# Channel cross-attention followed by a sign-weight gated feed-forward block

A Trainium2 kernel in raw Bass, and a series of changes to it. Each change is traced through the code, then its result is given.

The kernel works on four batches: it projects the context to `qkt`, takes a softmax over a 512 by 512 energy, and adds the product with the normalised `x` back into `xs`. During attention passes 1 to 3 and just after them, ACT takes signs of the three weight matrices, PE transposes them, ACT copies them into `w1t`, `w2t` and `w3t`, and DVE sums their absolute values for `scales`. The feed-forward part then runs over 16 row tiles of four chunks each: `up`, Silu gating, int8 group quantisation, a transpose, a split into `hid_hi` by ACT and `hid_lo` by DVE, and `down` into `DOWN_BANK`. SP, ACT, PE, DVE and GpSimd each run their own program, and counting semaphores order them. The feed-forward tiles take over the SBUF space that `early.close()` releases.

## The inputs

The reference program's inputs, by name, type and shape:

~~~text
x: float32 [4, 512, 512]
ctx_1024: float32 [4, 512, 256]
L0_xattn_Wq: float32 [128, 256]
L0_xattn_bq: float32 [128]
L0_xattn_Wk: float32 [128, 256]
L0_xattn_bk: float32 [128]
L0_ffn_w1: float32 [2048, 512]
L0_ffn_w2: float32 [2048, 512]
L0_ffn_w3: float32 [512, 2048]
~~~

## The kernel

This version passes the check below.

~~~python
from contextlib import ExitStack
import concourse.bass as bass
from concourse import mybir
ALU = mybir.AluOpType
ACT = mybir.ActivationFunctionType
AX = mybir.AxisListType
F32 = mybir.dt.float32
F32R = mybir.dt.float32r
I8 = mybir.dt.int8
BF16 = mybir.dt.bfloat16
P = 128
GROUP = 64
QB = 127.0
EPS = 1e-5
def xattn_ffn(nc, x, ctx_in, wq, bq, wk, bk, w1, w2, w3, out):
    B, L, N = x.shape
    C = ctx_in.shape[2]
    D = wq.shape[0]
    F = w1.shape[0]
    M = N
    LT = L // P
    NT = N // P
    CT = C // P
    T = B * LT
    CH = 512
    NCH = F // CH
    KC = CH // P
    G = CH // GROUP
    FB = F // B
    FT = FB // P
    MB = M // B
    assert D == P and N == CH and FB == CH and MB == P and M == CH and NCH == 4 and LT == 4
    x_rows = x.rearrange("b (t p) n -> b p t n", p=P)
    ctx_rows = ctx_in.rearrange("b (t p) c -> b p t c", p=P)
    w1_dram = w1.rearrange("(b t p) k -> b p t k", b=B, p=P)
    w2_dram = w2.rearrange("(b t p) k -> b p t k", b=B, p=P)
    w3_dram = w3.rearrange("(b p) f -> b p f", b=B)
    out_rows = out.rearrange("b (t p) n -> (b t) p n", p=P)
    with ExitStack() as stack:
        def sb(name, shape, dt=F32, at=stack):
            return at.enter_context(nc.sbuf_tensor(name, shape, dt))
        def sem(name):
            return stack.enter_context(nc.semaphore(name))
        xs = sb("xs", [P, T, N])
        w1t = sb("w1t", [P, NT, F], F32R)
        w2t = sb("w2t", [P, NT, F], F32R)
        w3t = sb("w3t", [P, F // P, M], F32R)
        ident = sb("ident", [P, P])
        ident16 = sb("ident16", [P, P], BF16)
        mean_of_all = sb("mean_of_all", [P, P])
        abs_sums = sb("abs_sums", [P, 3, B])
        abs_sum = sb("abs_sum", [P, 3])
        scales = sb("scales", [P, 3])
        minus_half = sb("minus_half", [P, LT])
        stats = sb("stats", [P, LT, 6])
        mean_var = sb("mean_var", [P, LT, 2])
        var_eps = sb("var_eps", [P, LT])
        rstd = sb("rstd", [P, LT])
        wqk = sb("wqk", [P, 2, C])
        wqkt = sb("wqkt", [P, 2, CT, D])
        bqk = sb("bqk", [P, 2])
        ctxt = sb("ctxt", [P, CT, N])
        qkt = sb("qkt", [P, 2, N])
        nmax = sb("nmax", [P, NT])
        psum_row = sb("psum_row", [P, NT])
        inv_row = sb("inv_row", [P, NT])
        pt = sb("pt", [P, NT, N])
        xnt = sb("xnt", [P, NT, L])
        early = ExitStack()
        xn = sb("xn", [P, LT, N], at=early)
        probs = sb("probs", [P, NT, N], at=early)
        cs = sb("cs", [P, NT, C], at=early)
        w_rows = [sb(f"w_rows{i}", [P, F], at=early) for i in range(2)]
        w_sign = sb("w_sign", [P, 3, F], BF16, at=early)
        early.close()
        x1n = sb("x1n", [P, M])
        in_max = sb("in_max", [P, G])
        in_step = sb("in_step", [P, G])
        in_inv = sb("in_inv", [P, G])
        in_int = sb("in_int", [P, M], I8)
        in_deq = sb("in_deq", [P, M])
        in_hi = sb("in_hi", [P, 2, NT, P], F32R)
        in_lo = sb("in_lo", [P, 2, NT, P], F32R)
        silu = sb("silu", [P, 2, CH])
        hid_max = sb("hid_max", [P, G])
        hid_step = sb("hid_step", [P, G])
        hid_inv = sb("hid_inv", [P, G])
        hid = sb("hid", [P, 2, CH])
        hid_int = sb("hid_int", [P, CH], I8)
        hid_deq = sb("hid_deq", [P, 2, CH])
        hid_hi = sb("hid_hi", [P, 2, KC, P], F32R)
        hid_lo = sb("hid_lo", [P, 2, KC, P], F32R)
        outs = sb("outs", [P, 2, M])
        bank = [stack.enter_context(nc.psum_tensor(f"bank{i}", [P, CH], F32)) for i in range(8)]
        CTXT_BANK = [bank[0], bank[1]]
        SIGN_BANK = [bank[i] for i in (2, 5, 1, 4, 3, 2)]
        QK_BANK = [bank[7], bank[0]]
        ENERGY_BANK = [bank[6], bank[7], bank[0], bank[1]]
        VALUE_BANK = [bank[4], bank[3], bank[2], bank[5]]
        LAST_SIGN_BANK = [bank[i] for i in (2, 5, 1, 4, 6, 7)]
        LAST_VALUE_BANK = [bank[4], bank[3], bank[5], bank[4]]
        XNT_BANK = [bank[6], bank[7], bank[0], bank[1]]
        PT_BANK = [bank[4], bank[5], bank[6], bank[7]]
        UP_BANK = [[bank[0], bank[1]], [bank[2], bank[3]]]
        DOWN_BANK = [bank[4], bank[5]]
        TURN_BANK = [bank[6], bank[7]]
        ident_ready = sem("ident_ready")
        ident16_ready = sem("ident16_ready")
        consts_ready = sem("consts_ready")
        wqk_loaded = sem("wqk_loaded")
        bqk_loaded = sem("bqk_loaded")
        ctx_loaded = sem("ctx_loaded")
        x_loaded = sem("x_loaded")
        w_loaded = [sem(f"w{i + 1}_loaded") for i in range(3)]
        wqk_turned = sem("wqk_turned")
        wqkt_ready = sem("wqkt_ready")
        ctx_turned = sem("ctx_turned")
        ctxt_ready = sem("ctxt_ready")
        w_signed = sem("w_signed")
        w_turned = sem("w_turned")
        signs_ready = sem("signs_ready")
        abs_summed = sem("abs_summed")
        abs_total = sem("abs_total")
        scale_summed = sem("scale_summed")
        scales_ready = sem("scales_ready")
        qk_done = sem("qk_done")
        qkt_ready = sem("qkt_ready")
        energy_done = sem("energy_done")
        max_ready = sem("max_ready")
        exp_done = sem("exp_done")
        inv_ready = sem("inv_ready")
        probs_ready = sem("probs_ready")
        probs_turned = sem("probs_turned")
        pt_ready = sem("pt_ready")
        stats_ready = sem("stats_ready")
        mean_var_ready = sem("mean_var_ready")
        var_eps_ready = sem("var_eps_ready")
        rstd_ready = sem("rstd_ready")
        xn_ready = sem("xn_ready")
        xn_turned = sem("xn_turned")
        xnt_ready = sem("xnt_ready")
        values_done = sem("values_done")
        x1_ready = sem("x1_ready")
        up_done = sem("up_done")
        silu_done = sem("silu_done")
        hid_done = sem("hid_done")
        hid_max_done = sem("hid_max_done")
        hid_step_done = sem("hid_step_done")
        hid_inv_done = sem("hid_inv_done")
        hid_int_done = sem("hid_int_done")
        hid_deq_done = sem("hid_deq_done")
        hid_turned = sem("hid_turned")
        hid_hi_done = sem("hid_hi_done")
        hid_lo_done = sem("hid_lo_done")
        down_done = sem("down_done")
        in_stats_done = sem("in_stats_done")
        in_mean_var_done = sem("in_mean_var_done")
        in_var_eps_done = sem("in_var_eps_done")
        in_rstd_done = sem("in_rstd_done")
        x1n_done = sem("x1n_done")
        in_max_done = sem("in_max_done")
        in_step_done = sem("in_step_done")
        in_inv_done = sem("in_inv_done")
        in_int_done = sem("in_int_done")
        in_deq_done = sem("in_deq_done")
        in_turned = sem("in_turned")
        in_hi_done = sem("in_hi_done")
        in_lo_done = sem("in_lo_done")
        out_done = sem("out_done")
        out_stored = [sem(f"out_stored{i}") for i in range(2)]
        block = stack.enter_context(nc.Block())
        @block.sync
        def _(sp):
            def load_rows(b):
                if b > 0:
                    sp.wait_ge(ctx_turned, 2 * b)
                    sp.dma_start(cs[:], ctx_rows[b]).then_inc(ctx_loaded, 16)
                    sp.wait_ge(x_loaded, 16 * b)
                sp.dma_start(xs[:, LT * b:LT * b + LT, :], x_rows[b]).then_inc(x_loaded, 16)
            def load_weights(b, n):
                dst = w_rows[n % 2][:]
                if n < 2:
                    dst = dst.rearrange("p (t k) -> p t k", t=FT)
                before = 3 * b + (0, -1, 1)[n]
                if before > 0:
                    sp.wait_ge(w_signed, before)
                    sp.wait_ge(abs_summed, before)
                sp.dma_start(dst, (w1_dram, w2_dram, w3_dram)[n][b]).then_inc(w_loaded[n], 16)
            sp.dma_start(wqk[:, 0, :], wq).then_inc(wqk_loaded, 16)
            sp.dma_start(cs[:], ctx_rows[0]).then_inc(ctx_loaded, 16)
            load_rows(0)
            load_weights(0, 0)
            load_weights(0, 1)
            for b in range(1, B):
                load_rows(b)
                load_weights(b - 1, 2)
                load_weights(b, 1)
                load_weights(b, 0)
            load_weights(B - 1, 2)
            def store(i, first):
                for s in range(2):
                    if s == 0 and not first:
                        sp.wait_ge(out_stored[1], 16 * i)
                    sp.wait_ge(out_done, 2 * i + s + 1)
                    sp.dma_start(out_rows[2 * i + s], outs[:, s, :]).then_inc(out_stored[s], 16)
            store(0, True)
            with sp.Fori(1, T // 2) as i:
                store(i, False)
            for s in range(2):
                sp.wait_ge(out_stored[s], 16 * (T // 2))
        @block.gpsimd
        def _(pool):
            nc.gpsimd.memset(ident[:], 0.0).then_inc(ident_ready, 1)
            pool.wait_ge(ident_ready, 1)
            nc.gpsimd.affine_select(out=ident[:], in_=ident[:], compare_op=ALU.not_equal, fill=1.0, base=0,
                                    pattern=[[-1, P]], channel_multiplier=1).then_inc(ident_ready, 1)
            pool.wait_ge(ident_ready, 2)
            nc.gpsimd.tensor_copy(ident16[:], ident[:]).then_inc(ident16_ready, 1)
            nc.gpsimd.memset(mean_of_all[:], 1.0 / (F * M)).then_inc(consts_ready, 1)
            nc.gpsimd.memset(minus_half[:], -0.5).then_inc(consts_ready, 1)
            pool.wait_ge(consts_ready, 2)
            with pool.Fori(0, B) as b:
                pool.wait_ge(var_eps_ready, b + 1)
                nc.gpsimd.tensor_tensor(rstd[:], var_eps[:], minus_half[:], ALU.pow).then_inc(rstd_ready, 1)
            with pool.Fori(0, T) as t:
                pool.wait_ge(in_var_eps_done, t + 1)
                nc.gpsimd.tensor_tensor(rstd[:, 0:1], var_eps[:, 0:1], minus_half[:, 0:1],
                                        ALU.pow).then_inc(in_rstd_done, 1)
        @block.tensor
        def _(pe):
            def turn_weights(b, n, banks=SIGN_BANK):
                which, j = n // 2, n % 2
                dst = banks[n][:].bitcast(BF16)
                if j == 0:
                    pe.wait_ge(w_signed, 3 * b + n // 2 + 1)
                for i in range(2 * FT):
                    if which == 2:
                        col = (8 * j + i) * P
                    else:
                        col = (i % FT) * M + (2 * j + i // FT) * P
                    mm = nc.tensor.transpose(dst[:, i * P:(i + 1) * P], w_sign[:, which, col:col + P], ident16[:])
                mm.then_inc(w_turned, 1)
            def values(b, lt, banks):
                for nt in range(NT):
                    if lt == 0:
                        pe.wait_ge(pt_ready, 4 * b - 3 + nt)
                    mm = nc.tensor.matmul(banks[lt][:], xnt[:, nt, lt * P:(lt + 1) * P], pt[:, nt, :],
                                          start=(nt == 0), stop=(nt == NT - 1))
                mm.then_inc(values_done, 1)
            def attention(b, first):
                if not first:
                    pe.wait_ge(xnt_ready, 4 * b)
                pe.wait_ge(ctx_loaded, 16 * b + 16)
                for c in range(CT):
                    for nt in range(NT):
                        mm = nc.tensor.transpose(CTXT_BANK[c][:, nt * P:(nt + 1) * P],
                                                 cs[:, nt, c * P:(c + 1) * P], ident[:])
                    mm.then_inc(ctx_turned, 1)
                if not first:
                    values(b, 0, VALUE_BANK)
                pe.wait_ge(ctxt_ready, 2 * b + 2)
                for i in range(2):
                    for c in range(CT):
                        mm = nc.tensor.matmul(QK_BANK[i][:], wqkt[:, i, c, :], ctxt[:, c, :],
                                              start=(c == 0), stop=(c == CT - 1))
                    mm.then_inc(qk_done, 1)
                if not first:
                    pe.wait_ge(signs_ready, 6 * b - 6)
                    turn_weights(b - 1, 0)
                    values(b, 1, VALUE_BANK)
                    turn_weights(b - 1, 1)
                    turn_weights(b - 1, 2)
                pe.wait_ge(qkt_ready, 2 * b + 2)
                for mt in range(NT):
                    if mt == 3 and not first:
                        pe.wait_ge(signs_ready, 6 * b - 3)
                    nc.tensor.matmul(ENERGY_BANK[mt][:], qkt[:, 0, mt * P:(mt + 1) * P], qkt[:, 1, :],
                                     start=True, stop=True).then_inc(energy_done, 1)
                if not first:
                    pe.wait_ge(x1_ready, 4 * b - 3)
                    turn_weights(b - 1, 3)
                    values(b, 2, VALUE_BANK)
                    pe.wait_ge(x1_ready, 4 * b - 2)
                    turn_weights(b - 1, 4)
                    values(b, 3, VALUE_BANK)
                    pe.wait_ge(x1_ready, 4 * b - 1)
                    turn_weights(b - 1, 5)
                pe.wait_ge(xn_ready, 4 * b + 4)
                for nt in range(NT):
                    pe.wait_ge(exp_done, 4 * b + nt + 1)
                    for lt in range(LT):
                        mm = nc.tensor.transpose(XNT_BANK[nt][:, lt * P:(lt + 1) * P],
                                                 xn[:, lt, nt * P:(nt + 1) * P], ident[:])
                    mm.then_inc(xn_turned, 1)
                pe.wait_ge(probs_ready, 4 * b + 4)
                for nt in range(NT):
                    if nt == 0 and not first:
                        pe.wait_ge(signs_ready, 6 * b - 2)
                    if nt == 1 and not first:
                        pe.wait_ge(x1_ready, 4 * b)
                    if nt >= 2:
                        pe.wait_ge(xnt_ready, 4 * b + nt - 1)
                    for mt in range(NT):
                        mm = nc.tensor.transpose(PT_BANK[nt][:, mt * P:(mt + 1) * P],
                                                 probs[:, mt, nt * P:(nt + 1) * P], ident[:])
                    mm.then_inc(probs_turned, 1)
            def turn_input(t, slot, n):
                pe.wait_ge(in_deq_done, t + 1)
                for k in range(NT):
                    mm = nc.tensor.transpose(TURN_BANK[n % 2][:, k * P:(k + 1) * P],
                                             in_deq[:, k * P:(k + 1) * P], ident[:])
                mm.then_inc(in_turned, 1)
            def up(i, s, first):
                slot = s // 4
                if s % 4 == 0:
                    pe.wait_ge(in_lo_done, 2 * i + slot + 1)
                if not first or s >= 2:
                    pe.wait_ge(hid_done, 8 * i + s - 1)
                for k in range(NT):
                    if k == NT // 2 and not (first and s < 2):
                        turn_hidden(8 * i + s - 2, (s - 2) % 8, first)
                    for part in (in_hi, in_lo):
                        for y, w in ((0, w1t), (1, w2t)):
                            mm = nc.tensor.matmul(UP_BANK[s % 2][y][:], part[:, slot, k, :],
                                                  w[:, k, (s % 4) * CH:(s % 4 + 1) * CH],
                                                  start=(k == 0 and part is in_hi),
                                                  stop=(k == NT - 1 and part is in_lo))
                mm.then_inc(up_done, 1)
            def turn_hidden(c, s, first):
                pe.wait_ge(hid_deq_done, c + 1)
                if s % 4 == 2:
                    pe.wait_ge(hid_lo_done, c)
                if first and s == 0:
                    pe.wait_ge(signs_ready, 6 * B)
                n = 5 * (s // 4) + (3, 4, 6, 7)[s % 4]
                for k in range(KC):
                    mm = nc.tensor.transpose(TURN_BANK[n % 2][:, k * P:(k + 1) * P],
                                             hid_deq[:, s % 2, k * P:(k + 1) * P], ident[:])
                mm.then_inc(hid_turned, 1)
            def down(c, s, tile, first):
                pe.wait_ge(hid_hi_done, c + 1)
                if s == 0 and first:
                    pe.wait_ge(x1_ready, T)
                elif s % 4 == 0 and not first:
                    pe.wait_ge(out_done, tile - 1)
                n = 0
                for part in (hid_hi, hid_lo):
                    if part is hid_lo:
                        pe.wait_ge(hid_lo_done, c + 1)
                    for k in range(KC):
                        mm = nc.tensor.matmul(DOWN_BANK[s // 4][:], part[:, s % 2, k, :],
                                              w3t[:, (s % 4) * KC + k, :],
                                              start=(s % 4 == 0 and n == 0),
                                              stop=(s % 4 == 3 and n == 2 * KC - 1))
                        n += 1
                mm.then_inc(down_done, 1)
            def pair(i, first):
                for s in range(8):
                    c = 8 * i + s
                    if s % 4 == 0 and not (first and s == 0):
                        turn_input(2 * i + s // 4, s // 4, 5 * (s // 4))
                    if not first or s >= 3:
                        down(c - 3, (s - 3) % 8, 2 * i + (s - 3) // 4, first)
                    if first and s == 1:
                        pe.wait_ge(abs_total, 1)
                        pe.wait_ge(consts_ready, 2)
                        nc.tensor.matmul(TURN_BANK[1][:, 0:3], mean_of_all[:], abs_sum[:],
                                         start=True, stop=True).then_inc(scale_summed, 1)
                        turn_weights(B - 1, 4, LAST_SIGN_BANK)
                        values(B, 3, LAST_VALUE_BANK)
                        pe.wait_ge(scales_ready, 1)
                        turn_weights(B - 1, 5, LAST_SIGN_BANK)
                        pe.wait_ge(x1_ready, T - 2)
                    up(i, s, first)
            pe.wait_ge(ident_ready, 2)
            pe.wait_ge(wqk_loaded, 32)
            for i in range(2):
                for c in range(CT):
                    mm = nc.tensor.transpose(bank[7][:, (CT * i + c) * P:(CT * i + c + 1) * P],
                                             wqk[:, i, c * P:(c + 1) * P], ident[:])
            mm.then_inc(wqk_turned, 1)
            pe.wait_ge(wqkt_ready, 1)
            attention(0, True)
            pe.wait_ge(ident16_ready, 1)
            with pe.Fori(1, B) as b:
                attention(b, False)
            pe.wait_ge(xnt_ready, T)
            values(B, 0, LAST_VALUE_BANK)
            pe.wait_ge(signs_ready, 6 * B - 6)
            turn_weights(B - 1, 0, LAST_SIGN_BANK)
            values(B, 1, LAST_VALUE_BANK)
            turn_weights(B - 1, 1, LAST_SIGN_BANK)
            turn_weights(B - 1, 2, LAST_SIGN_BANK)
            turn_input(0, 0, 0)
            pe.wait_ge(x1_ready, T - 3)
            turn_weights(B - 1, 3, LAST_SIGN_BANK)
            pe.wait_ge(signs_ready, 6 * B - 4)
            values(B, 2, LAST_VALUE_BANK)
            pe.wait_ge(signs_ready, 6 * B - 2)
            pair(0, True)
            with pe.Fori(1, T // 2) as i:
                pair(i, False)
            last = NCH * T
            turn_hidden(last - 2, 6, False)
            down(last - 3, 5, T - 1, False)
            down(last - 2, 6, T - 1, False)
            turn_hidden(last - 1, 7, False)
            down(last - 1, 7, T - 1, False)
        @block.scalar
        def _(act):
            def take_signs(b, n):
                act.wait_ge(w_loaded[n], 16 * b + 16)
                nc.scalar.activation(w_sign[:, n, :], w_rows[n % 2][:], ACT.Sign).then_inc(w_signed, 1)
            def store_signs(b, n, banks=SIGN_BANK):
                which, j = n // 2, n % 2
                act.wait_ge(w_turned, 6 * b + n + 1)
                src = banks[n][:].bitcast(BF16)
                if which == 2:
                    dst = w3t[:, 8 * j:8 * j + 8, bass.ds(MB * b, MB)]
                    src = src.rearrange("p (i m) -> p i m", i=8)
                else:
                    dst = (w1t, w2t)[which][:, 2 * j:2 * j + 2, bass.ds(FB * b, FB)]
                    src = src.rearrange("p (k f) -> p k f", k=2)
                nc.scalar.copy(dst, src).then_inc(signs_ready, 1)
            def attention(b, first):
                for c in range(CT):
                    act.wait_ge(ctx_turned, 2 * b + c + 1)
                    if not first:
                        act.wait_ge(qk_done, 2 * b)
                    nc.scalar.copy(ctxt[:, c, :], CTXT_BANK[c][:]).then_inc(ctxt_ready, 1)
                if first:
                    act.wait_ge(bqk_loaded, 32)
                else:
                    take_signs(b - 1, 0)
                for i in range(2):
                    act.wait_ge(qk_done, 2 * b + i + 1)
                    if not first:
                        act.wait_ge(energy_done, 4 * b)
                    nc.scalar.activation(qkt[:, i, :], QK_BANK[i][:], ACT.Identity,
                                         bias=bqk[:, i:i + 1]).then_inc(qkt_ready, 1)
                if not first:
                    store_signs(b - 1, 0)
                    take_signs(b - 1, 1)
                    for n in range(1, 3):
                        store_signs(b - 1, n)
                    take_signs(b - 1, 2)
                for mt in range(NT):
                    act.wait_ge(max_ready, 4 * b + mt + 1)
                    if not first:
                        act.wait_ge(probs_turned, 4 * b)
                    nc.scalar.activation(probs[:, mt, :], ENERGY_BANK[mt][:], ACT.Exp, bias=nmax[:, mt:mt + 1],
                                         accum_out=psum_row[:, mt:mt + 1]).then_inc(exp_done, 1)
                if not first:
                    for n in range(3, 6):
                        store_signs(b - 1, n)
                for nt in range(NT):
                    act.wait_ge(probs_turned, 4 * b + nt + 1)
                    if not first:
                        act.wait_ge(values_done, 4 * b)
                    nc.scalar.copy(pt[:, nt, :], PT_BANK[nt][:]).then_inc(pt_ready, 1)
            def split_input(t, slot, n):
                act.wait_ge(in_turned, t + 1)
                nc.scalar.copy(in_hi[:, slot], TURN_BANK[n % 2][:].rearrange("p (k r) -> p k r", k=NT)
                               ).then_inc(in_hi_done, 1)
            def silu_chunk(c, s, first):
                act.wait_ge(up_done, c + 1)
                if not first:
                    act.wait_ge(hid_done, c - 1)
                nc.scalar.activation(silu[:, s % 2, :], UP_BANK[s % 2][0][:], ACT.Silu,
                                     scale=scales[:, 0:1]).then_inc(silu_done, 1)
            def split_hidden(c, s, first):
                act.wait_ge(hid_turned, c + 1)
                if not first:
                    act.wait_ge(down_done, c - 1)
                n = 5 * (s // 4) + (3, 4, 6, 7)[s % 4]
                nc.scalar.copy(hid_hi[:, s % 2], TURN_BANK[n % 2][:].rearrange("p (k r) -> p k r", k=KC)
                               ).then_inc(hid_hi_done, 1)
            def pair(i, first):
                for s in range(8):
                    c = 8 * i + s
                    if s % 4 == 0 and not (first and s == 0):
                        split_input(2 * i + s // 4, s // 4, 5 * (s // 4))
                    if not first or s >= 1:
                        silu_chunk(c - 1, (s - 1) % 8, first and s < 3)
                    if first and s == 1:
                        store_signs(B - 1, 4, LAST_SIGN_BANK)
                        store_signs(B - 1, 5, LAST_SIGN_BANK)
                    if not first or s >= 2:
                        split_hidden(c - 2, (s - 2) % 8, first and s < 4)
            act.dma_start(wqk[:, 1, :], wk).then_inc(wqk_loaded, 16)
            act.dma_start(bqk[:, 0:1], bq.rearrange("(d o) -> d o", o=1)).then_inc(bqk_loaded, 16)
            act.dma_start(bqk[:, 1:2], bk.rearrange("(d o) -> d o", o=1)).then_inc(bqk_loaded, 16)
            act.wait_ge(wqk_turned, 1)
            nc.scalar.copy(wqkt[:], bank[7][:].rearrange("p (i c d) -> p i c d", i=2, c=CT)).then_inc(wqkt_ready, 1)
            attention(0, True)
            with act.Fori(1, B) as b:
                attention(b, False)
            take_signs(B - 1, 0)
            store_signs(B - 1, 0, LAST_SIGN_BANK)
            take_signs(B - 1, 1)
            store_signs(B - 1, 1, LAST_SIGN_BANK)
            store_signs(B - 1, 2, LAST_SIGN_BANK)
            split_input(0, 0, 0)
            store_signs(B - 1, 3, LAST_SIGN_BANK)
            take_signs(B - 1, 2)
            act.wait_ge(scales_ready, 1)
            pair(0, True)
            with act.Fori(1, T // 2) as i:
                pair(i, False)
            last = NCH * T
            silu_chunk(last - 1, 7, False)
            split_hidden(last - 2, 6, False)
            split_hidden(last - 1, 7, False)
        @block.vector
        def _(dve):
            def add_values(b, lt, banks=VALUE_BANK):
                dve.wait_ge(values_done, 4 * b - 3 + lt)
                row = xs[:, bass.ds(LT * b - LT + lt, 1), :].rearrange("p o n -> p (o n)")
                nc.vector.tensor_tensor(row, banks[lt][:], row, ALU.add).then_inc(x1_ready, 1)
            def sum_abs(b, n):
                dve.wait_ge(w_loaded[n], 16 * b + 16)
                nc.vector.tensor_reduce(abs_sums[:, n, bass.ds(b, 1)], w_rows[n % 2][:], AX.X, ALU.add,
                                        apply_absolute_value=True).then_inc(abs_summed, 1)
            def attention(b, first):
                dve.wait_ge(x_loaded, 16 * b + 16)
                for lt in range(LT):
                    row = xs[:, bass.ds(LT * b + lt, 1), :].rearrange("p o n -> p (o n)")
                    nc.vector.bn_stats(stats[:, lt, :], row).then_inc(stats_ready, 1)
                dve.wait_ge(stats_ready, 4 * b + 4)
                if not first:
                    sum_abs(b - 1, 0)
                for lt in range(LT):
                    nc.vector.bn_aggr(mean_var[:, lt, :], stats[:, lt, :]).then_inc(mean_var_ready, 1)
                dve.wait_ge(mean_var_ready, 4 * b + 4)
                nc.vector.tensor_scalar(var_eps[:], mean_var[:, :, 1], EPS, None, ALU.add).then_inc(var_eps_ready, 1)
                if not first:
                    add_values(b, 0)
                dve.wait_ge(rstd_ready, b + 1)
                if not first:
                    dve.wait_ge(xn_turned, 4 * b)
                for lt in range(LT):
                    row = xs[:, bass.ds(LT * b + lt, 1), :].rearrange("p o n -> p (o n)")
                    nc.vector.tensor_scalar(xn[:, lt, :], row, mean_var[:, lt, 0:1], rstd[:, lt:lt + 1],
                                            ALU.subtract, ALU.mult).then_inc(xn_ready, 1)
                if not first:
                    sum_abs(b - 1, 1)
                    add_values(b, 1)
                for mt in range(NT):
                    dve.wait_ge(energy_done, 4 * b + mt + 1)
                    nc.vector.tensor_reduce(nmax[:, mt:mt + 1], ENERGY_BANK[mt][:], AX.X, ALU.max,
                                            negate=True).then_inc(max_ready, 1)
                for mt in range(NT):
                    dve.wait_ge(exp_done, 4 * b + mt + 1)
                    nc.vector.reciprocal(inv_row[:, mt:mt + 1], psum_row[:, mt:mt + 1]).then_inc(inv_ready, 1)
                    dve.wait_ge(inv_ready, 4 * b + mt + 1)
                    nc.vector.tensor_scalar(probs[:, mt, :], probs[:, mt, :], inv_row[:, mt:mt + 1], None,
                                            ALU.mult).then_inc(probs_ready, 1)
                if not first:
                    sum_abs(b - 1, 2)
                    add_values(b, 2)
                    add_values(b, 3)
                for nt in range(NT):
                    dve.wait_ge(xn_turned, 4 * b + nt + 1)
                    nc.vector.tensor_copy(xnt[:, nt, :], XNT_BANK[nt][:]).then_inc(xnt_ready, 1)
            def input_stats(t):
                row = xs[:, bass.ds(t, 1), :].rearrange("p o n -> p (o n)")
                nc.vector.bn_stats(stats[:, 0, :], row).then_inc(in_stats_done, 1)
            def input_mean(t):
                nc.vector.bn_aggr(mean_var[:, 0, :], stats[:, 0, :]).then_inc(in_mean_var_done, 1)
                dve.wait_ge(in_mean_var_done, t + 1)
                nc.vector.tensor_scalar(var_eps[:, 0:1], mean_var[:, 0, 1:2], EPS, None,
                                        ALU.add).then_inc(in_var_eps_done, 1)
            def input_norm(t):
                row = xs[:, bass.ds(t, 1), :].rearrange("p o n -> p (o n)")
                dve.wait_ge(in_rstd_done, t + 1)
                nc.vector.tensor_scalar(x1n[:], row, mean_var[:, 0, 0:1], rstd[:, 0:1],
                                        ALU.subtract, ALU.mult).then_inc(x1n_done, 1)
                dve.wait_ge(x1n_done, t + 1)
                nc.vector.tensor_reduce(in_max[:], x1n[:].rearrange("p (g k) -> p g k", k=GROUP), AX.X, ALU.max,
                                        apply_absolute_value=True).then_inc(in_max_done, 1)
            def input_step(t):
                dve.wait_ge(in_max_done, t + 1)
                nc.vector.tensor_scalar(in_step[:], in_max[:], EPS, 1.0 / QB, ALU.max,
                                        ALU.mult).then_inc(in_step_done, 1)
                dve.wait_ge(in_step_done, t + 1)
                nc.vector.reciprocal(in_inv[:], in_step[:]).then_inc(in_inv_done, 1)
            def input_quant(t, first):
                dve.wait_ge(in_inv_done, t + 1)
                nc.vector.tensor_tensor(in_int[:].rearrange("p (g k) -> p g k", k=GROUP),
                                        x1n[:].rearrange("p (g k) -> p g k", k=GROUP),
                                        in_inv[:].unsqueeze(2).to_broadcast([P, G, GROUP]),
                                        ALU.mult).then_inc(in_int_done, 1)
                dve.wait_ge(in_int_done, t + 1)
                if not first:
                    dve.wait_ge(in_turned, t)
                nc.vector.tensor_tensor(in_deq[:].rearrange("p (g k) -> p g k", k=GROUP),
                                        in_int[:].rearrange("p (g k) -> p g k", k=GROUP),
                                        in_step[:].unsqueeze(2).to_broadcast([P, G, GROUP]),
                                        ALU.mult).then_inc(in_deq_done, 1)
            def split_input(t, slot, n):
                dve.wait_ge(in_hi_done, t + 1)
                nc.vector.tensor_tensor(in_lo[:, slot], TURN_BANK[n % 2][:].rearrange("p (k r) -> p k r", k=NT),
                                        in_hi[:, slot].bitcast(F32), ALU.subtract).then_inc(in_lo_done, 1)
            def hidden(c, s):
                dve.wait_ge(silu_done, c + 1)
                nc.vector.scalar_tensor_tensor(hid[:, s % 2, :], UP_BANK[s % 2][1][:], scales[:, 1:2],
                                               silu[:, s % 2, :], ALU.mult, ALU.mult).then_inc(hid_done, 1)
            def quantise(c, s, first):
                grouped = hid[:, s % 2, :].rearrange("p (g k) -> p g k", k=GROUP)
                dve.wait_ge(hid_done, c + 1)
                nc.vector.tensor_reduce(hid_max[:], grouped, AX.X, ALU.max,
                                        apply_absolute_value=True).then_inc(hid_max_done, 1)
                dve.wait_ge(hid_max_done, c + 1)
                nc.vector.tensor_scalar(hid_step[:], hid_max[:], EPS, 1.0 / QB, ALU.max,
                                        ALU.mult).then_inc(hid_step_done, 1)
                dve.wait_ge(hid_step_done, c + 1)
                nc.vector.reciprocal(hid_inv[:], hid_step[:]).then_inc(hid_inv_done, 1)
                dve.wait_ge(hid_inv_done, c + 1)
                nc.vector.tensor_tensor(hid_int[:].rearrange("p (g k) -> p g k", k=GROUP), grouped,
                                        hid_inv[:].unsqueeze(2).to_broadcast([P, G, GROUP]),
                                        ALU.mult).then_inc(hid_int_done, 1)
                dve.wait_ge(hid_int_done, c + 1)
                if not first:
                    dve.wait_ge(hid_turned, c - 1)
                nc.vector.tensor_tensor(hid_deq[:, s % 2, :].rearrange("p (g k) -> p g k", k=GROUP),
                                        hid_int[:].rearrange("p (g k) -> p g k", k=GROUP),
                                        hid_step[:].unsqueeze(2).to_broadcast([P, G, GROUP]),
                                        ALU.mult).then_inc(hid_deq_done, 1)
            def split_hidden(c, s):
                n = 5 * (s // 4) + (3, 4, 6, 7)[s % 4]
                dve.wait_ge(hid_hi_done, c + 1)
                nc.vector.tensor_tensor(hid_lo[:, s % 2], TURN_BANK[n % 2][:].rearrange("p (k r) -> p k r", k=KC),
                                        hid_hi[:, s % 2].bitcast(F32), ALU.subtract).then_inc(hid_lo_done, 1)
            def add_out(t, slot, i):
                dve.wait_ge(down_done, NCH * (t + 1))
                if i is not None:
                    dve.wait_ge(out_stored[0], 16 * i)
                row = xs[:, bass.ds(t, 1), :].rearrange("p o n -> p (o n)")
                nc.vector.scalar_tensor_tensor(outs[:, slot, :], DOWN_BANK[slot][:], scales[:, 2:3], row,
                                               ALU.mult, ALU.add).then_inc(out_done, 1)
            def pair(i, first, last):
                for s in range(8):
                    c, t = 8 * i + s, 2 * i + s // 4
                    prepare = not (last and s >= 4)
                    if s % 4 == 0 and not (first and s == 0):
                        split_input(t, s // 4, 5 * (s // 4))
                    if not first or s >= 1:
                        hidden(c - 1, (s - 1) % 8)
                    if prepare and s % 4 == 1:
                        input_mean(t + 1)
                    if not first or s >= 1:
                        quantise(c - 1, (s - 1) % 8, first and s < 3)
                    if first and s == 1:
                        add_values(B, 3, LAST_VALUE_BANK)
                    if not first or s >= 2:
                        split_hidden(c - 2, (s - 2) % 8)
                    if prepare and s % 4 == 0:
                        input_stats(t + 1)
                        dve.wait_ge(in_stats_done, t + 2)
                    if prepare and s % 4 == 1:
                        input_norm(t + 1)
                    if prepare and s % 4 == 2:
                        input_step(t + 1)
                        input_quant(t + 1, False)
                    if s == 3 and not first:
                        add_out(t - 1, 1, i)
                    if s == 7:
                        add_out(t - 1, 0, None if first else i)
            attention(0, True)
            with dve.Fori(1, B) as b:
                attention(b, False)
            input_stats(0)
            dve.wait_ge(in_stats_done, 1)
            input_mean(0)
            sum_abs(B - 1, 0)
            input_norm(0)
            input_step(0)
            add_values(B, 0, LAST_VALUE_BANK)
            input_quant(0, True)
            sum_abs(B - 1, 1)
            add_values(B, 1, LAST_VALUE_BANK)
            split_input(0, 0, 0)
            sum_abs(B - 1, 2)
            dve.wait_ge(abs_summed, 3 * B)
            nc.vector.tensor_reduce(abs_sum[:], abs_sums[:], AX.X, ALU.add).then_inc(abs_total, 1)
            add_values(B, 2, LAST_VALUE_BANK)
            dve.wait_ge(scale_summed, 1)
            nc.vector.tensor_copy(scales[:], TURN_BANK[1][:, 0:3]).then_inc(scales_ready, 1)
            dve.wait_ge(scales_ready, 1)
            pair(0, True, False)
            with dve.Fori(1, T // 2 - 1) as i:
                pair(i, False, False)
            pair(T // 2 - 1, False, True)
            last = NCH * T
            hidden(last - 1, 7)
            split_hidden(last - 2, 6)
            quantise(last - 1, 7, False)
            split_hidden(last - 1, 7)
            add_out(T - 1, 1, T // 2)
_INS = ['x', 'ctx_1024', 'L0_xattn_Wq', 'L0_xattn_bq', 'L0_xattn_Wk', 'L0_xattn_bk',
        'L0_ffn_w1', 'L0_ffn_w2', 'L0_ffn_w3']
_OUTS = [((4, 512, 512), 'float32')]
def kernel(**inputs):
    import numpy as _np
    import concourse.bacc as _bacc
    from concourse import mybir as _mybir
    from concourse.bass_utils import run_bass_kernel_spmd as _run
    nc = _bacc.Bacc("TRN2", target_bir_lowering=False, num_devices=1)
    arrays, args = {}, []
    for name in _INS:
        a = _np.ascontiguousarray(inputs[name])
        arrays[f"in_{name}_dram"] = a
        args.append(nc.dram_tensor(f"in_{name}_dram", a.shape, _mybir.dt.from_np(a.dtype), kind="ExternalInput").ap())
    for i, (shape, dtype) in enumerate(_OUTS):
        dt = _mybir.dt.from_np(_np.dtype(dtype))
        args.append(nc.dram_tensor(f"out_{i}_dram", shape, dt, kind="ExternalOutput").ap())
    xattn_ffn(nc, *args)
    r = _run(nc, [arrays], core_ids=[0])
    got = tuple(r.results[0][f"out_{i}_dram"] for i in range(len(_OUTS)))
    return got[0]
~~~

## The check

Each version is built for the chip and then run in the instruction-level simulator with its race detector on. The run must end, and the outputs must be finite and agree with the reference within bounds. A version can fail by a data race (a PSUM bank conflict among them), a semaphore race, a deadlock, NaN or inf, wrong values, a read of memory that it has not written, or a refusal by the build. The simulator fills memory that was never written with NaN and refuses most reads of bytes that still belong to an earlier tile.

## Change 1, to the kernel above

~~~diff
--- before.py
+++ after.py
@@ -187,7 +187,7 @@
                     sp.wait_ge(abs_summed, before)
                 sp.dma_start(dst, (w1_dram, w2_dram, w3_dram)[n][b]).then_inc(w_loaded[n], 16)
             sp.dma_start(wqk[:, 0, :], wq).then_inc(wqk_loaded, 16)
-            sp.dma_start(cs[:], ctx_rows[0]).then_inc(ctx_loaded, 16)
+            sp.dma_start(wqk[:, 1, :], wk).then_inc(wqk_loaded, 16)
             load_rows(0)
             load_weights(0, 0)
             load_weights(0, 1)
@@ -338,16 +338,14 @@
                                              hid_deq[:, s % 2, k * P:(k + 1) * P], ident[:])
                 mm.then_inc(hid_turned, 1)
             def down(c, s, tile, first):
-                pe.wait_ge(hid_hi_done, c + 1)
+                pe.wait_ge(hid_lo_done, c + 1)
                 if s == 0 and first:
                     pe.wait_ge(x1_ready, T)
                 elif s % 4 == 0 and not first:
                     pe.wait_ge(out_done, tile - 1)
                 n = 0
-                for part in (hid_hi, hid_lo):
-                    if part is hid_lo:
-                        pe.wait_ge(hid_lo_done, c + 1)
-                    for k in range(KC):
+                for k in range(KC):
+                    for part in (hid_hi, hid_lo):
                         mm = nc.tensor.matmul(DOWN_BANK[s // 4][:], part[:, s % 2, k, :],
                                               w3t[:, (s % 4) * KC + k, :],
                                               start=(s % 4 == 0 and n == 0),
@@ -428,9 +426,7 @@
                     if not first:
                         act.wait_ge(qk_done, 2 * b)
                     nc.scalar.copy(ctxt[:, c, :], CTXT_BANK[c][:]).then_inc(ctxt_ready, 1)
-                if first:
-                    act.wait_ge(bqk_loaded, 32)
-                else:
+                if not first:
                     take_signs(b - 1, 0)
                 for i in range(2):
                     act.wait_ge(qk_done, 2 * b + i + 1)
@@ -487,11 +483,12 @@
                         store_signs(B - 1, 5, LAST_SIGN_BANK)
                     if not first or s >= 2:
                         split_hidden(c - 2, (s - 2) % 8, first and s < 4)
-            act.dma_start(wqk[:, 1, :], wk).then_inc(wqk_loaded, 16)
+            act.dma_start(cs[:], ctx_rows[0]).then_inc(ctx_loaded, 16)
             act.dma_start(bqk[:, 0:1], bq.rearrange("(d o) -> d o", o=1)).then_inc(bqk_loaded, 16)
             act.dma_start(bqk[:, 1:2], bk.rearrange("(d o) -> d o", o=1)).then_inc(bqk_loaded, 16)
             act.wait_ge(wqk_turned, 1)
             nc.scalar.copy(wqkt[:], bank[7][:].rearrange("p (i c d) -> p i c d", i=2, c=CT)).then_inc(wqkt_ready, 1)
+            act.wait_ge(bqk_loaded, 32)
             attention(0, True)
             with act.Fori(1, B) as b:
                 attention(b, False)
~~~

The change swaps the queues that load `wk` and the first `cs`, moves the `bqk_loaded` wait ahead of `attention(0, True)`, and makes `down` wait on `hid_lo_done` alone and interleave `hid_hi` with `hid_lo`. Two things are to be checked: whether `hid_lo_done` at `c + 1` is reachable and also covers ACT's write of `hid_hi`, and whether `start` and `stop` still bracket each `DOWN_BANK` group.

DVE's `split_hidden` for chunk `c` issues `dve.wait_ge(hid_hi_done, c + 1)`, then writes `hid_lo` and adds one to `hid_lo_done`. The count in `hid_hi_done` comes from ACT's copy into `hid_hi`, so `hid_lo_done` at `c + 1` stands behind both writes. PE calls `down` for chunk `c` at step `c + 3`. The latest that the chain needs from PE, `turn_hidden` for chunk `c` and `up` for chunk `c + 1`, was issued at steps `c + 2` and `c + 1`, so the count is reachable.

`n` is 0 before both loops and grows once per matmul, through 8 values for `KC` = 4. `start` is true at `n == 0` of a chunk with `s % 4 == 0`, and `stop` at `n == 7` of one with `s % 4 == 3`. Each group of 32 matmuls in a bank opens once and closes once.

The two `wqk` loads still sum to 32. The first `cs` load still gives `ctx_loaded` 16, and SP's next one waits for `ctx_turned` at 2. ACT's `act.wait_ge(bqk_loaded, 32)` precedes its reads of `bqk`.

Verdict: it passes the check.

Result: the version passed the check.

## Change 2, on top of change 1

~~~diff
--- before.py
+++ after.py
@@ -338,7 +338,7 @@
                                              hid_deq[:, s % 2, k * P:(k + 1) * P], ident[:])
                 mm.then_inc(hid_turned, 1)
             def down(c, s, tile, first):
-                pe.wait_ge(hid_lo_done, c + 1)
+                pe.wait_ge(hid_hi_done, c + 1)
                 if s == 0 and first:
                     pe.wait_ge(x1_ready, T)
                 elif s % 4 == 0 and not first:
~~~

The change makes the opening wait of `down` name `hid_hi_done` instead of `hid_lo_done`, while the matmuls keep alternating between `hid_hi` and `hid_lo`. Two things are to be checked: whether DVE's write of `hid_lo[:, s % 2]` for chunk `c` is ordered before the matmuls that read it, and whether DVE's read of `TURN_BANK[n % 2]` is ordered before the next transpose into that bank.

In `down`, each pass of the `k` loop issues a matmul on `hid_hi` and then one on `hid_lo`, behind `pe.wait_ge(hid_hi_done, c + 1)`, which ACT's copy raises. DVE's `split_hidden` waits for that same count and only then starts the subtract that writes `hid_lo`, so one increment releases writer and reader together. Chunk 0 comes at `s == 3` of `pair(0, True)`. There `pe.wait_ge(x1_ready, T)` is met by `add_values(B, 3, LAST_VALUE_BANK)` at DVE's step 1, while the subtract stands at step 2 behind six instructions on chunk 1. PE's first `hid_lo_done` wait, in `turn_hidden`, comes at `s == 4`.

The bank stays guarded. For `s % 4 == 2` that wait counts to `c`; other transposes wait for `hid_deq_done` or `in_deq_done`, raised behind the reading subtract in a queue that the Trainium skill's "PSUM — Partial Sum Buffer" calls strict FIFO.

The second matmul of chunk 0 thus reads slot 0 of `hid_lo` ahead of its first write, in space that `early.close()` released and where the second `w_rows` buffer lay.

Verdict: it reads memory that it has not written, or goes out of bounds.

Result: the version read memory that it had not written, or went out of bounds.

~~~text
RuntimeError: Attempt to read data for sbuf tensor hid_lo (id: 53) accessed memory that's potentially conflicting with
  - w_rows1 (line 41, 
~~~

## Change 3, to the kernel above

~~~diff
--- before.py
+++ after.py
@@ -338,7 +338,7 @@
                                              hid_deq[:, s % 2, k * P:(k + 1) * P], ident[:])
                 mm.then_inc(hid_turned, 1)
             def down(c, s, tile, first):
-                pe.wait_ge(hid_hi_done, c + 1)
+                pe.wait_ge(hid_lo_done, c + 1)
                 if s == 0 and first:
                     pe.wait_ge(x1_ready, T)
                 elif s % 4 == 0 and not first:
~~~

The change makes the opening wait of `down` name `hid_lo_done` instead of `hid_hi_done`, and keeps the later `hid_lo_done` wait and the matmul order. Two things are to be checked: whether `hid_lo_done` at `c + 1` implies that ACT has written `hid_hi[:, s % 2]` for that chunk, and whether DVE can reach that count without any instruction PE issues after the wait.

ACT's `split_hidden` waits for `hid_turned` at `c + 1`, copies `TURN_BANK[n % 2]` into `hid_hi[:, s % 2]` and adds one to `hid_hi_done`. DVE's `split_hidden` waits for `hid_hi_done` at `c + 1`, subtracts that `hid_hi` from the bank and adds one to `hid_lo_done` with its write of `hid_lo`. Each chunk adds one to each semaphore, so `hid_lo_done` at `c + 1` implies that the copy for chunk `c` is finished. The four `hid_hi` matmuls read complete data, and the later wait on the same count is already met.

PE calls `down` for chunk `c` at step `c + 3`. The chain needs `turn_hidden` for `c`, issued inside `up` at step `c + 2`. It needs `down_done` at `c - 1` and `up_done` at `c + 2`, both issued at step `c + 1`. An `add_out` ahead of it on DVE asks for `down_done` at `c - 2` at most.

After the loop, `turn_hidden(last - 2, 6, False)` and `turn_hidden(last - 1, 7, False)` each precede the `down` of their chunk. No count waits on a later PE instruction.

Verdict: it passes the check.

Result: the version passed the check.
